# A change to a kernel

A Trainium2 kernel in raw Bass. Each change is traced through the code before it is run; then its result is given, and at the end why.

## The inputs

From the reference program:

~~~python
kernel_name = 'mk_gnn_preln_d4_gnn_r8_bb0fb2'
~~~

The reference program's inputs, by name, type and shape:

~~~text
x: float32 [6250, 128]
src: int32 [100000]
dst: int32 [100000]
edge_attr_128: float32 [100000, 128]
L0_gnn_W: float32 [128, 128]
L0_gnn_att_src: float32 [128]
L0_gnn_att_dst: float32 [128]
L0_gnn_bias: float32 [128]
L1_gnn_Wq: float32 [4, 128, 128]
L1_gnn_Wk: float32 [4, 128, 128]
L1_gnn_gamma: float32 [512]
L1_gnn_beta: float32 [512]
L1_gnn_Wr: float32 [512, 128]
L1_gnn_br: float32 [512]
L1_gnn_Wo: float32 [128, 512]
L1_gnn_bo: float32 [128]
L2_gnn_W_node: float32 [128, 128]
L2_gnn_b_node: float32 [128]
L2_gnn_W_e1: float32 [128, 128]
L2_gnn_b_e1: float32 [128]
L2_gnn_W_e2: float32 [128, 128]
L2_gnn_b_e2: float32 [128]
L2_gnn_W_fc1: float32 [128, 128]
L2_gnn_b_fc1: float32 [128]
L2_gnn_W_fc2: float32 [128, 128]
L2_gnn_b_fc2: float32 [128]
L3_gnn_W1: float32 [128, 256]
L3_gnn_b1: float32 [256]
L3_gnn_W2: float32 [256, 128]
L3_gnn_b2: float32 [128]
~~~

## The kernel

This version passes the check below. Parts that the changes do not touch are left out, as marked.

~~~python
from contextlib import ExitStack
import numpy as np
import concourse.bass as bass
from concourse import mybir
P = 128
C = 8
RING = 4
RING0 = 16
ROUND, GATHERED = 5, 3
IN_SETUP, IN_TABLES, IN_MAXIMA = 14, 30, 20
W_NARROW = 16
CW = 128
# ... lines 13 to 29 left out
ds = bass.ds
# ... lines 31 to 36 left out
class Chain:
    def __init__(self, eng, sem, before=0):
        self.eng, self.sem, self.before, self.n = eng, sem, before, 0
# ... lines 40 to 43 left out
    def wait(self):
        self.eng.wait_ge(self.sem, self.before + self.n)
# ... lines 46 to 54 left out
    semaphore = nc.alloc_semaphore(name)
# ... lines 56 to 146 left out
def slabs(k):
    edges = [k.NG * n // 4 for n in range(5)]
    return [(first, last) for first, last in zip(edges[:-1], edges[1:]) if last > first]
def slab_of(k, g):
    return next(n for n, (first, last) in enumerate(slabs(k)) if first <= g < last)
def load_x(sp, k, m, x_from, x_loaded):
    for n, (first, last) in enumerate(slabs(k)):
        cols = slice(first * G4, last * G4)
        sp.dma_start(m.x[:, cols, :], x_from.rearrange("(n p) d -> p n d", p=P)[:, cols, :]).then_inc(x_loaded[n], 16)
def add_bias(pool, k, m, bias, x_loaded, biased):
    for n, (first, last) in enumerate(slabs(k)):
        pool.wait_ge(x_loaded[n], 16)
        for g in range(first, last):
# ... lines 160 to 165 left out
def norm_phase(nc, k, m, name, table=None, x_from=None, x_to=None, early=None, measured=True, product=None):
    NB, NG = k.NB, k.NG
    every = 6 if product is not None else 3
    by_vector = [g for g in range(NG) if g % every == every - 1]
    by_scalar = [g for g in range(NG) if g not in by_vector]
    with ExitStack() as ctx:
# ... lines 172 to 185 left out
        if product is not None:
# ... lines 187 to 194 left out
        with nc.Block() as block:
            @block.vector
            def _(v):
                if not measured:
                    for n, (first, last) in enumerate(slabs(k)):
                        if x_from is not None:
                            v.wait_ge(x_loaded[n], 16)
                        for g in range(first, last):
# ... lines 203 to 211 left out
                def rows(g):
                    count = by_vector.index(g)
                    if table is not None and g >= 4:
# ... lines 215 to 229 left out
                if product is not None:
# ... lines 231 to 234 left out
                for g in range(NG):
# ... lines 236 to 238 left out
                    if product is not None and g >= 1:
                        give(g - 1)
                if product is not None:
                    give(NG - 1)
                v.wait_ge(t_free, NG)
            if early is not None:
# ... lines 245 to 248 left out
            def _(act):
                if early is not None:
# ... lines 251 to 254 left out
                for g in by_scalar:
                    if g >= 4:
                        act.wait_ge(t_ready, g - 3)
                        if table is not None:
# ... lines 259 to 264 left out
            def _(pe):
                if early is not None:
                    pe.wait_ge(constants, 1)
                def turn(g):
# ... lines 269 to 282 left out
                if product is not None:
                    pe.wait_ge(w_loaded, 32)
                turn(0)
                for g in range(NG):
                    if g + 1 < NG:
                        turn(g + 1)
                    if product is not None:
                        multiply(g)
            @block.sync
            def _(sp):
                if x_from is not None:
                    load_x(sp, k, m, x_from, x_loaded)
                if product is not None:
                    sp.dma_start(w[:], product[0]).then_inc(w_loaded, 16)
                    sp.dma_start(bias[:], product[1].partition_broadcast(P)).then_inc(w_loaded, 16)
                if early is not None:
                    sp.dma_start(m.src_idx[:], k.dram["src_tl"]).then_inc(early.idx_loaded, 16)
                if x_to is not None:
                    sp.dma_start(x_to.rearrange("(n p) d -> p n d", p=P), m.x[:]).then_inc(x_kept, 16)
                if table is not None:
# ... lines 303 to 305 left out
                if product is not None:
# ... lines 307 to 311 left out
                if table is not None:
                    for r in range(4):
                        sp.wait_ge(stored[r], 16 * ((NG - r + 3) // 4))
                if x_to is not None:
# ... lines 316 to 384 left out
def lookup_phase(nc, k, m, s_el, early):
# ... lines 386 to 388 left out
    with ExitStack() as ctx:
# ... lines 390 to 401 left out
        with nc.Block() as block:
# ... lines 403 to 420 left out
            def _(v):
# ... lines 422 to 424 left out
                def make(at):
                    v.wait_ge(place_ready[at.r], 16 * (at.turn + 1))
# ... lines 427 to 465 left out
        rows = [sb(f"rows{n}", [P, TB + 1, P], F32) for n in range(3)]
# ... lines 467 to 545 left out
                    v.wait_ge(turned, 2 * n + 1)
                    v.tensor_copy(m.tl[:, n, 0:GN], t_ps[n][0][:]).then_inc(taken, 1)
                v.wait_ge(taken, 6)
class At:
    def __init__(self, k, w, i, j, ring=RING):
        turn = i + j // ring
        self.w, self.r, self.b = w, j % ring, j % 2
        self.chunk = turn * ring + self.r
        self.n, self.turn, self.pair = self.chunk, turn, turn * (ring // 2) + self.r // 2
        if w is not None:
            self.n = w * k.NC + self.chunk
            self.turn = w * ((k.NC - self.r + ring - 1) // ring) + turn
            self.pair = w * (k.NC // 2) + self.pair
def steps(eng, k, w, count, body, ring=RING):
    full = count // ring
    with eng.Fori(0, full) as i:
        for j in range(ring):
            body(lambda d, i=i, j=j: At(k, w, i, j + d, ring))
    for j in range(count % ring):
        body(lambda d, j=j: At(k, w, full, j + d, ring))
class Item:
    def __init__(self, turn, j):
        self.turn = turn + j // 4
        self.n, self.r, self.b = turn * 4 + j, j % 4, j % 2
def skewed(eng, count, place, slots):
    full = max(0, (count - 4) // 4)
    def ends(first, last):
        for i in range(first, last):
            for offset, body in slots:
                if 0 <= i + offset < count:
                    body(place(0, i + offset))
    ends(-2, 2)
    if full:
        with eng.Fori(0, full) as turn:
            for i in range(2, 6):
                for offset, body in slots:
                    body(place(turn, i + offset))
    ends(2 + 4 * full, count + 2)
def over_chunks(eng, k, wide, body, ring=RING):
    if not wide:
        steps(eng, k, None, k.NC, lambda at: body(at(0)), ring)
    else:
        with eng.Fori(0, k.NW) as w:
            steps(eng, k, w, k.NC, lambda at: body(at(0)))
def over_chunks_lagged(eng, k, wide, first, second, per_window=None, ring=RING):
    def both(at):
        first(at(1))
        second(at(0))
    def run(w, ring):
        first(At(k, w, 0, 0, ring))
        steps(eng, k, w, k.NC - 1, both, ring)
        second(At(k, w, 0, k.NC - 1, ring))
    if not wide:
        run(None, ring)
    else:
        with eng.Fori(0, k.NW) as w:
            run(w, RING)
            per_window(w)
def both_paths(eng, m, path):
    narrow = eng.value_load(m.narrow_i[:], min_val=0, max_val=1)
    with eng.If(narrow != 0):
        path(False)
    with eng.Else():
        path(True)
def bases_of(eng, nc, k, table, chunk, w, most=None):
    if w is not None:
        return [w * CW] * C
    _, values = nc.values_load_multi_w_load_instructions(
        table[0:1, ds(chunk * C, C)], engines=(eng.engine,), min_val=0, max_val=k.N - 1 if most is None else most,
        skip_runtime_bounds_check_because="setup_phase bounds the bases, and takes this path only where the others fit")
    return values
def chunk_window(eng, k, m, at):
    if at.w is not None:
        return at.w * CW
    return eng.value_load(m.base_i[0:1, ds(at.chunk * C, 1)], min_val=0, max_val=k.N - 1)
def tile_windows(eng, nc, k, m, at):
    return [0] * C if at.w is not None else bases_of(eng, nc, k, m.rel_i, at.chunk, None, CW - W_NARROW)
def clear_bank(pe, m, bank, cols):
    pe.matmul(bank[:, 0:cols], m.zeros[:], m.zeros[:].unsqueeze(1).to_broadcast([1, cols // P, P]), start=True, stop=False)
def gather_chunk(pool, rows, idx, arrived, table):
# ... lines 626 to 631 stand in the diff
    pool.tensor_copy(m.idx[b][:, 0:count * C], m.src_idx[:, ds(turn * (RING * C), count * C)]).then_inc(ready, 1)
def early_semaphores(nc, name):
    early = Names()
    early.gathered = [nc.alloc_semaphore(f"{name}gathered{r}") for r in range(RING)]
    early.idx_ready = nc.alloc_semaphore(name + "idx_ready")
    early.idx_seen = nc.alloc_semaphore(name + "idx_seen")
    early.all = early.gathered + [early.idx_ready, early.idx_seen]
    return early
def early_rows(nc, name, rows, begun):
    early = Names()
    early.rows, early.begun = rows, begun
    early.gathered = [nc.alloc_semaphore(f"{name}gathered{r}") for r in range(len(rows))]
    early.idx_loaded, early.dst_loaded = nc.alloc_semaphore(name + "idx_loaded"), nc.alloc_semaphore(name + "dst_loaded")
    early.all = early.gathered + [early.idx_loaded, early.dst_loaded]
    return early
def gather_straight(pool, k, m, early, table, first, count):
    for n in range(first, min(first + count, len(early.rows) * C)):
        pool.indirect_dma_start(early.rows[n // C][:, n % C, :], None, table,
                                bass.IndirectOffsetOnAxis(ap=m.src_idx[:, n:n + 1], axis=0)).then_inc(early.gathered[n // C], 16)
def first_turn(pool, k, m, early, table):
    copy_indices(pool, m, 0, 0, turn_size(k, 0), early.idx_ready)
# ... lines 653 to 659 stand in the diff
    if s.early is not None:
        for landed in s.early.gathered:
            pool.wait_ge(landed, 16 * C)
            pool.sem_inc(s.idx_seen, 1)
    def chunk_rows(at):
        idx = m.idx[0][:, at.r * C:(at.r + 1) * C]
        pool.wait_ge(s.rows_free[at.r], at.turn + 1)
        pool.sem_inc(s.idx_seen, 1)
        pool.tensor_copy(idx, m.src_idx[:, ds(at.chunk * C, C)]).then_inc(s.idx_ready, 1)
        pool.wait_ge(s.idx_ready, at.n + 1)
        pool.sem_inc(s.idx_seen, 1)
        gather_chunk(pool, m.rows[at.r], idx, s.gathered_w[at.r], table)
    over_chunks(pool, k, True, chunk_rows)
def gather_in_order(pool, k, m, s, table):
    first = 0 if s.early is None else 1
    idx_ready = s.idx_ready if s.early is None else s.early.idx_ready
    turns = -(-k.NC // RING)
    def one_turn(turn, b, count, ahead):
        pool.wait_ge(idx_ready, turn + 1)
        pool.sem_inc(s.idx_seen, 1)
        for r in range(count):
            pool.wait_ge(s.rows_free[r], turn + 1)
# ... lines 682 to 688 stand in the diff
    if loops:
        with pool.Fori(0, loops) as i:
            for n in range(2):
                one_turn(i * 2 + first + n, (first + n) % 2, RING, RING)
    for turn in range(first + 2 * loops, turns):
        one_turn(turn, turn % 2, turn_size(k, turn), turn_size(k, turn + 1))
def gather_long_ring(pool, k, m, s, table):
    ring = len(s.rows)
    turns = -(-k.NC // ring)
    size = lambda turn: min(ring, k.NC - turn * ring)
    def copy(turn, b, count):
        pool.tensor_copy(s.idx[b][:, 0:count * C], m.src_idx[:, ds(turn * (ring * C), count * C)]).then_inc(s.idx_ready, 1)
    def one_turn(turn, b, count, following):
        pool.wait_ge(s.idx_ready, turn)
        pool.sem_inc(s.idx_seen, 1)
        for r in range(count):
            pool.wait_ge(s.rows_free[r], turn + 1)
# ... lines 706 to 712 stand in the diff
        for n in range(2):
            one_turn(i * 2 + 1 + n, n, ring, ring)
    for turn in range(1 + 2 * loops, turns):
        one_turn(turn, (turn - 1) % 2, size(turn), size(turn + 1) if turn + 1 < turns else 0)
def gather_program(pool, k, m, s, table, wide):
    (gather_by_window if wide else gather_in_order)(pool, k, m, s, table)
def arrived(s, at):
    return (s.gathered if at.w is None else s.gathered_w)[at.r]
def edge_resources(nc, m, ctx, name, onehots=2, early=None, onehot_width=CW):
    sb = lambda n, s, d: ctx.enter_context(nc.sbuf_tensor(name + n, s, d))
    sem = lambda n: new_semaphore(nc, m, name + n)
    s = Names()
    s.early = early
    s.rows = m.rows if onehot_width == CW else early.rows
    s.onehot_wide = None
    s.onehot = [sb(f"onehot{b}", [P, C * onehot_width], F32) for b in range(onehots)]
    s.rows_free = [sem(f"rows_free{b}") for b in range(len(s.rows))]
    s.gathered = [sem(f"gathered{b}") for b in range(RING)] if early is None else early.gathered
    s.gathered_w = s.gathered if early is None else [sem(f"gathered_w{b}") for b in range(RING)]
    s.idx_ready, s.idx_seen = sem("idx_ready"), sem("idx_seen")
    s.agg_ready, s.agg_free, s.added = sem("agg_ready"), sem("agg_free"), sem("added")
    s.chain = sem("chain")
    return s, sb, sem
def onehot_view(s, wide, b):
    W = CW if wide else W_NARROW
    if wide and s.onehot_wide is not None:
        return s.onehot_wide[b].rearrange("p (t w) -> p t w", w=W)
    at = s.onehot[b] if len(s.onehot) == 2 else s.onehot[0]
    first = b * C * W if len(s.onehot) == 1 and not wide else 0
    return at[:, first:first + C * W].rearrange("p (t w) -> p t w", w=W)
def onehot_of(v, m, s, chunk, w, b):
    W = W_NARROW if w is None else CW
    view = onehot_view(s, w is not None, b)
    nodes = (m.iota_f if w is None else m.iota_w)[:, 0:W]
    where = m.place_f[:, ds(chunk * C, C)]
    return view, v.tensor_tensor(view, nodes.unsqueeze(1).to_broadcast([P, C, W]),
                                 where.unsqueeze(2).to_broadcast([P, C, W]), ALU.is_equal)
def next_window(v, m, chain, w):
    v.tensor_scalar(m.iota_w[:], m.iota_w[:], float(CW), None, ALU.add).then_inc(chain, 1)
    v.wait_ge(chain, w + 1)
def attention_edges(nc, k, m, acc, ad, early):
    STEPS = C + 7
    with ExitStack() as ctx:
        s, sb, sem = edge_resources(nc, m, ctx, "e0_", early=early, onehot_width=W_NARROW)
        wide_part = lambda first, count: m.more[:, first * C * CW:(first + count) * C * CW]
        s.onehot_wide = [wide_part(b, 1) for b in range(2)]
        masked_of = {False: sb("masked", [P, C * W_NARROW], F32)[:], True: wide_part(2, 1)}
        ade = sb("ade", [P, C], F32)
        uv = sb("uv", [P, 2, C], F32)
        diff = sb("diff", [P, C], F32)
        pl = [sb(f"pl{b}", [P, C, 2], F32) for b in range(2)]
        weights_of = {False: [sb(f"weights{b}", [P, C * 2 * W_NARROW], F32)[:] for b in range(2)],
                      True: [wide_part(3 + 2 * b, 2) for b in range(2)]}
        agg = [ctx.enter_context(nc.psum_tensor(f"e0_agg{n}", [P, 512], F32)) for n in range(2)]
        diff_ready, p_ready, weights_ready = sem("diff_ready"), sem("p_ready"), sem("weights_ready")
        windows, cleared = sem("windows"), sem("cleared")
        s.idx = [sb(f"idx{b}", [P, len(s.rows) * C], I32) for b in range(2)]
        with nc.Block() as block:
            @block.gpsimd
            def _(pool):
                gather_straight(pool, k, m, early, k.table[0], early.begun, len(s.rows) * C)
                both_paths(pool, m, lambda wide: gather_by_window(pool, k, m, s, k.table[0]) if wide
                           else gather_long_ring(pool, k, m, s, k.table[0]))
            @block.scalar
            def _(act):
                def p_of(at):
                    n, chunk, w, b = at.n, at.chunk, at.w, at.b
                    act.wait_ge(diff_ready, n + 1)
                    act.activation(pl[b][:, :, 0], diff[:], ACT.Exp).then_inc(p_ready, 1)
                clear_by_scalar(act, m, acc[:, 1, :]).then_inc(cleared, 1)
                both_paths(act, m, lambda wide: over_chunks(act, k, wide, p_of, RING if wide else len(s.rows)))
            @block.vector
            def _(v):
                for free in s.rows_free:
                    v.sem_inc(free, 1)
                v.sem_inc(s.agg_free, 2)
                v.memset(acc[:, 0, :], 0.0).then_inc(cleared, 1)
                v.wait_ge(cleared, 2)
                def path(wide):
                    W = CW if wide else W_NARROW
                    weights = weights_of[wide]
                    if wide:
                        for landed in early.gathered:
# ... lines 796 to 831 left out
            def _(pe):
                def path(wide):
                    W = CW if wide else W_NARROW
                    weights = weights_of[wide]
                    def sums(at):
# ... lines 837 to 839 left out
                        pe.wait_ge(arrived(s, at), (at.turn + 1) * 16 * C)
# ... lines 841 to 847 left out
                        ins.then_inc(s.agg_ready, 1)
                    over_chunks(pe, k, wide, sums, RING if wide else len(s.rows))
                both_paths(pe, m, path)
def reset_windows(v, m, chain):
    v.tensor_copy(m.iota_w[:], m.iota_f[:]).then_inc(chain, 1)
    v.wait_ge(chain, 1)
class Round:
    def __init__(self, number, half, static):
        self.n, self.b, self.half, self.static = number, number % 2 if static else None, half, static
def rounds_of(k):
    count = k.NC // ROUND
    return count, k.NC - count * ROUND
def over_rounds(eng, k, body):
    count, rest = rounds_of(k)
    assert count >= 4 and rest <= GATHERED
    loops = (count - 3) // 2
    for n in range(2):
        body(Round(n, 0, True))
    with eng.Fori(0, loops) as i:
        for b in range(2):
            at = Round(i * 2 + 2 + b, i + 1, False)
            at.b = b
            body(at)
    for n in range(2 + 2 * loops, count):
        body(Round(n, n // 2, True))
def mixed_sum_edges(nc, k, m, name, table):
    NB, NC = k.NB, k.NC
    COLS = NB * W_NARROW
    PART = COLS // 2
    L = 2 * C
    HOTS = 4
    GATHER = GATHERED
    rounds, rest = rounds_of(k)
    slab = [NB * n // 4 for n in range(5)]
    shares = [NB * 3 * n // (L - 1) for n in range(L)]
    with ExitStack() as ctx:
        sb = lambda n, s, d: ctx.enter_context(nc.sbuf_tensor(name + n, s, d))
        sem = lambda n: new_semaphore(nc, m, name + n)
        ps = lambda n, s: ctx.enter_context(nc.psum_tensor(name + n, s, F32))
        s = Names()
        acc = m.hT
        s.early, s.onehot_wide = None, None
        more = [sb(f"rows{n}", [P, C, P], F32) for n in range(2 * GATHER - RING)]
        s.rows = m.rows
        slots = m.rows + more
        counts = [sb(f"counts{b}", [P, NB, L * W_NARROW], BF16) for b in range(2)]
        nodes = sb("nodes", [P, 3, NB, P], BF16)
        whole = counts[1][:].rearrange("p n w -> p (n w)").bitcast(F32).rearrange("p (n d) -> p n d", d=P)
        low, key = sb("low", [P, k.T], F32), sb("key", [P, k.T], F32)
        whole_no = counts[0][:].rearrange("p n w -> p (n w)").bitcast(I32)[:, 0:k.T]
        valid = counts[0][:].rearrange("p n w -> p (n w)").bitcast(F32)[:, k.T:2 * k.T]
        number = sb("number", [P, COLS], F16)
        number_i = counts[1][:].rearrange("p n w -> p (n w)").bitcast(I32)[:, 0:COLS]
        number_b = sb("number_b", [P, P], BF16)
        low_hot = [sb(f"low_hot{n}", [P, P], BF16) for n in range(HOTS)]
        key_hot = [sb(f"key_hot{n}", [P, COLS], BF16) for n in range(HOTS)]
        place_hot = [sb(f"place_hot{n}", [P, C * W_NARROW], F32) for n in range(2)]
        s.onehot = [counts[b][:].rearrange("p n w -> p (n w)").bitcast(F32)[:, 0:C * CW] for b in range(2)]
        idx = [sb(f"idx{b}", [P, GATHER * C], I32) for b in range(2)]
        agg = [ps(f"agg{n}", [P, 512]) for n in range(2)]
        out_ps = [ps(f"out{n}", [P, 512]) for n in range(2)]
        count_ps = [ps(f"count{n}", [P, 2, 512]) for n in range(2)]
        s.rows_free = [sem(f"rows_free{b}") for b in range(len(slots))]
        s.gathered = [sem(f"gathered{b}") for b in range(len(slots))]
        s.gathered_w = s.gathered
        s.idx_ready, s.idx_seen = sem("idx_ready"), sem("idx_seen")
        s.agg_ready, s.agg_free, s.added = sem("agg_ready"), sem("agg_free"), sem("added")
        onehot_ready, start, windows = sem("onehot_ready"), sem("start"), sem("windows")
        number_ready, whole_loaded, keys = sem("number_ready"), sem("whole_loaded"), sem("keys")
        hot_ready, counted, count_free, products = sem("hot_ready"), sem("counted"), sem("count_free"), sem("products")
        placed_ready, window_added, part_ready, part_left = sem("placed_ready"), sem("window_added"), sem("part_ready"), sem("part_left")
        with nc.Block() as block:
            @block.sync
            def _(sp):
                sp.wait_ge(number_ready, 2)
                sp.dma_start(whole, table.rearrange("(n p) d -> p n d", p=P)).then_inc(whole_loaded, 16)
                sp.wait_ge(whole_loaded, 16)
            @block.gpsimd
            def _(pool):
                pool.iota(number_i, [[1, COLS]], base=0, channel_multiplier=0).then_inc(number_ready, 1)
# ... lines 928 to 943 stand in the diff
                        for j in range(GATHER):
                            pool.wait_ge(s.gathered[GATHER * b + j], (at.half + at.b) * (16 * C))
                            pool.sem_inc(s.idx_seen, 1)
                    pool.tensor_copy(idx[b][:, 0:count * C], m.src_idx[:, ds((at.n + 1) * (ROUND * C), count * C)]).then_inc(s.idx_ready, 1)
                def narrow():
                    def body(at):
                        gather_round(at)
                        if not (at.static and at.n == 0):
                            last = at.static and at.n == rounds - 1
                            copy_next(at, rest if last else GATHER)
                    over_rounds(pool, k, body)
                    b, half = rounds % 2, rounds // 2
                    pool.wait_ge(s.idx_ready, rounds - 1)
                    pool.sem_inc(s.idx_seen, 1)
                    for j in range(rest):
# ... lines 959 to 965 stand in the diff
                def narrow():
                    act.wait_ge(whole_loaded, 16)
                    def split(n):
                        part, q = n // 4, n % 4
                        if part:
                            act.wait_ge(part_left, n - 3)
                        rows = slice(slab[q], slab[q + 1])
                        act.activation(nodes[:, part, rows, :].rearrange("p n d -> p (n d)"),
                                       whole[:, rows, :].rearrange("p n d -> p (n d)"), ACT.Copy).then_inc(part_ready, 1)
                    def body(at):
                        first = at.static and at.n == 0
                        if at.static and at.n == 1:
                            act.wait_ge(part_left, 12)
                        if not (at.static and at.n < 2):
                            act.wait_ge(products, at.n - 1)
                        for t in range(L):
                            if first and t < 12:
                                split(t)
                            act.wait_ge(counted, at.n * L + t + 3)
                            act.activation(counts[at.b][:, :, t * W_NARROW:(t + 1) * W_NARROW].rearrange("p (h n) w -> p h n w", h=2),
                                           count_ps[t % 2][:, :, 0:PART].rearrange("p h (n w) -> p h n w", w=W_NARROW),
                                           ACT.Copy).then_inc(count_free, 1)
                    over_rounds(act, k, body)
                both_paths(act, m, lambda wide: None if wide else narrow())
            @block.vector
            def _(v):
                for free in s.rows_free:
                    v.sem_inc(free, 1)
                v.sem_inc(s.agg_free, 2)
                reset_windows(v, m, start)
                v.wait_ge(number_ready, 1)
                v.tensor_copy(number[:], number_i).then_inc(number_ready, 1)
                v.tensor_copy(number_b[:], m.iota_f[:]).then_inc(keys, 1)
                v.wait_ge(number_ready, 2)
                def wide_path():
                    def make(at):
                        onehot_of(v, m, s, at.chunk, at.w, at.b)[1].then_inc(onehot_ready, 1)
                    def add(at):
                        window = acc[:, ds(chunk_window(v, k, m, at), CW)]
                        v.wait_ge(s.agg_ready, at.n + 1)
                        v.tensor_tensor(window, window, agg[at.b][:, 0:CW], ALU.add).then_inc(s.added, 1)
                        v.wait_ge(s.added, at.n + 1)
                        v.sem_inc(s.agg_free, 1)
                        v.sem_inc(s.rows_free[at.r], 1)
                    v.wait_ge(whole_loaded, 16)
                    over_chunks_lagged(v, k, True, make, add, lambda w: next_window(v, m, windows, w))
                def narrow():
                    ch = Chain(v, keys, 1)
                    ch.step(v.tensor_scalar(whole_no, m.src_idx[:], P - 1, None, ALU.bitwise_and))
                    ch.step(v.tensor_copy(low[:], whole_no))
                    ch.step(v.tensor_scalar(whole_no, m.src_idx[:], 7, None, ALU.logical_shift_right))
                    ch.step(v.tensor_copy(key[:], whole_no))
                    ch.step(v.scalar_tensor_tensor(key[:], key[:], float(W_NARROW), m.place_f[:], ALU.mult, ALU.add))
                    ch.step(v.tensor_scalar(valid, m.place_f[:], float(W_NARROW), None, ALU.is_lt))
                    ch.step(v.scalar_tensor_tensor(key[:], key[:], 1.0, valid, ALU.add, ALU.mult))
                    ch.step(v.tensor_scalar(key[:], key[:], -1.0, None, ALU.add))
                    def leave(n):
                        part, q = n // 4, n % 4
                        v.wait_ge(part_ready, n + 1)
                        rows = slice(slab[q], slab[q + 1])
                        v.tensor_tensor(whole[:, rows, :], whole[:, rows, :], nodes[:, part, rows, :], ALU.subtract).then_inc(part_left, 1)
                    def hots(at, t):
                        tile = at.n * (ROUND * C) + GATHER * C + t
                        v.wait_ge(counted, 1 if at.static and at.n * L + t < HOTS - 2 else at.n * L + t + 3 - HOTS)
                        q = t % HOTS
                        v.tensor_scalar(low_hot[q][:], number_b[:], low[:, ds(tile, 1)], None, ALU.is_equal).then_inc(hot_ready, 1)
                        v.tensor_scalar(key_hot[q][:], number[:], key[:, ds(tile, 1)], None, ALU.is_equal).then_inc(hot_ready, 1)
                    def make(n, b, j):
                        chunk = n * ROUND + j
                        v.tensor_tensor(place_hot[b][:].rearrange("p (t w) -> p t w", w=W_NARROW),
                                        m.iota_f[:, 0:W_NARROW].unsqueeze(1).to_broadcast([P, C, W_NARROW]),
                                        m.place_f[:, ds(chunk * C, C)].unsqueeze(2).to_broadcast([P, C, W_NARROW]),
                                        ALU.is_equal).then_inc(placed_ready, 1)
                    def add(n, b, parity, j):
                        g = n * GATHER + j
                        base = v.value_load(m.base_i[0:1, ds((n * ROUND + j) * C, 1)], min_val=0, max_val=k.N - 1)
                        window = acc[:, ds(base, CW)]
                        v.wait_ge(s.agg_ready, g + 1)
                        v.tensor_tensor(window, window, agg[parity][:, 0:CW], ALU.add).then_inc(s.added, 1)
                        v.wait_ge(s.added, g + 1)
# ... lines 1046 to 1092 left out
            def _(pe):
                def wide_path():
                    def sums(at):
# ... lines 1096 to 1098 left out
                        pe.wait_ge(arrived(s, at), (at.turn + 1) * 16 * C)
# ... lines 1100 to 1105 left out
                def narrow():
                    def sums(n, half, b, j):
# ... lines 1108 to 1111 left out
                        pe.wait_ge(s.gathered[r], (half + 1) * (16 * C))
                        pe.wait_ge(placed_ready, g + 1)
                        for t in range(C):
                            ins = pe.matmul(agg[parity][:, ds(rel[t], W_NARROW)], slots[r][:, t, :],
# ... lines 1116 to 1125 left out
                    def multiply(n, b, first, last):
                        for i in range(first, last):
# ... lines 1128 to 1160 left out
def filter_edges(nc, k, m, acc):
    E = C * P
    SETUP = 15
    with ExitStack() as ctx:
# ... lines 1165 to 1181 left out
        def walk(eng, wide, slots, per_window=None):
            if not wide:
                skewed(eng, k.NC, lambda turn, j: At(k, None, turn, j), slots)
            else:
                with eng.Fori(0, k.NW) as w:
                    skewed(eng, k.NC, lambda turn, j: At(k, w, turn, j), slots)
                    if per_window:
                        per_window(w)
        with nc.Block() as block:
# ... lines 1191 to 1204 left out
            def _(pe):
# ... lines 1206 to 1210 left out
                def path(wide):
                    W = CW if wide else W_NARROW
# ... lines 1213 to 1261 left out
            def _(v):
# ... lines 1263 to 1282 left out
                def path(wide):
# ... lines 1284 to 1289 left out
                    def to_messages(at):
# ... lines 1291 to 1295 left out
                        v.wait_ge(arrived(s, at), (at.turn + 1) * 16 * C)
# ... lines 1297 to 1311 left out
def softmax_edges(nc, k, m, acc, shift_row, top, den, early):
    SHIFTS = 10
    with ExitStack() as ctx:
# ... lines 1315 to 1339 left out
        def shape(wide):
            W = CW if wide else W_NARROW
# ... lines 1342 to 1348 left out
        with nc.Block() as block:
# ... lines 1350 to 1384 left out
            def _(pe):
                def path(wide):
                    W, G, per = shape(wide)
                    windows_of = lambda at: tile_windows(pe, nc, k, m, at)
                    def turn_rows(at):
                        pe.wait_ge(arrived(s, at), (at.turn + 1) * 16 * C)
# ... lines 1391 to 1394 left out
                    def products(at, rel, between=None):
                        pe.wait_ge(key_ready[at.b], 16 * (at.pair + 1))
                        for g in range(per):
                            pe.wait_ge(x_free, at.n * per + g + 1)
                            to = x_ps[(at.b * per + g) % 2]
                            for q in range(G):
                                t = g * G + q
                                if t == C // 2 and between is not None:
# ... lines 1403 to 1780 left out
def softmax_output(nc, k, m, acc, factor):
# ... lines 1782 to 1784 left out
    with ExitStack() as ctx:
# ... lines 1786 to 1806 left out
        with nc.Block() as block:
# ... lines 1808 to 1895 left out
            def _(v):
# ... lines 1897 to 1915 left out
                def scale(g, between):
# ... lines 1917 to 1920 left out
                    if between is not None:
# ... lines 1922 to 1951 left out
                for g in range(NG):
                    before = (lambda: to_x(g - 1)) if g >= 1 else None
                    if g + 1 < NG:
                        group(g + 1, before)
                    elif before is not None:
                        before()
# ... lines 1958 to 1961 left out
def filter_output(nc, k, m, acc):
    NG = k.NG
    with ExitStack() as ctx:
# ... lines 1965 to 1973 left out
        with nc.Block() as block:
# ... lines 1975 to 1985 left out
            def _(pe):
                pe.wait_ge(loaded, 64)
                def first(g):
# ... lines 1989 to 1999 left out
                first(0)
                first(1)
                for g in range(NG):
                    if g + 2 < NG:
                        first(g + 2)
# ... lines 2005 to 2047 left out
def perceptron_output(nc, k, m, x_to):
    with ExitStack() as ctx:
# ... lines 2050 to 2056 left out
        with nc.Block() as block:
# ... lines 2058 to 2069 left out
            def _(pe):
                pe.wait_ge(loaded, 64)
                pe.sem_inc(mid_ready, 4)
                def first(at):
# ... lines 2074 to 2086 left out
                skewed(pe, k.NG, Item, [(1, first), (0, second)])
# ... lines 2088 to 2109 left out
def build(nc, k):
# ... lines 2111 to 2117 left out
    with ExitStack() as whole:
        m.src_idx = sbuf(whole, "src_idx", [P, k.T], I32)
# ... lines 2120 to 2130 left out
        m.rows = [sbuf(whole, f"rows{b}", [P, C, P]) for b in range(RING)]
        m.idx = [sbuf(whole, f"idx{b}", [P, RING * C], I32) for b in range(2)]
        m.hT = sbuf(whole, "hT", [P, k.NP])
        m.stats = m.rows[2][:, 0:G4, :].rearrange("p t d -> p (t d)")[:, 0:6 * k.NB].rearrange("p (n c) -> p n c", c=6)
        with ExitStack() as layer:
# ... lines 2136 to 2142 left out
            with ExitStack() as first:
                m.iota_i, m.part_i = sbuf(first, "iota_i", [P, P], I32), sbuf(first, "part_i", [P, 1], I32)
# ... lines 2145 to 2147 left out
                m.src_hi, m.as_part = sbuf(first, "src_hi", [P, k.T]), sbuf(first, "as_part", [P, 3, k.NB], BF16)
# ... lines 2149 to 2152 left out
                s_el = sbuf(first, "s_el", [P, k.T])
                m.dst_here, m.dst_beside = sbuf(first, "dst_here", [P, k.T], I32), sbuf(first, "dst_beside", [P, 2, k.T], I32)
# ... lines 2155 to 2163 left out
        early = early_semaphores(nc, "g1_")
# ... lines 2165 to 2192 left out
def kernel(**inputs):
# ... lines 2194 to 2239 left out
    k.table = [nc.dram_tensor(f"table{n}", (NP, P), F32).ap() for n in range(4)]
# ... lines 2241 to 2243 left out
~~~

## The check

Each version is built for the chip and then run in the instruction-level simulator with its race detector on. The run must end, and the outputs must be finite and agree with the reference within bounds. A version can fail by a data race, a semaphore race, a deadlock, NaN or inf, wrong values, a read of memory that it has not written, or a refusal by the build. The simulator fills memory that was never written with NaN and refuses most reads of bytes that still belong to an earlier tile. The race detector takes semaphore waits and drains, with what follows from them, as order. Queue order serves between TensorE's matmuls and transposes, except in the row-tile case below; on another engine it does not order a compute instruction's write after an earlier compute instruction's read, whatever the distance. It also counts as data races, when nothing orders them, two engines on one PSUM bank and 32-partition quadrant, reads included; two matmuls from different row tiles of one tiling mode into one bank and quadrant; and two Pool instructions in which different Q7 cores both read or both write the same 16 partitions, the cores being counted from each operand's start partition. A wait on an engine's compute instruction covers its earlier compute instructions. Most reads of SBUF or PSUM bytes last written under another tensor's name are refused, padding included.

## Change 1, to the kernel above

~~~diff
--- before.py
+++ after.py
@@ -626,6 +626,13 @@
     for t in range(C):
         pool.indirect_dma_start(rows[:, t, :], None, table, bass.IndirectOffsetOnAxis(ap=idx[:, t:t + 1], axis=0)
                                 ).then_inc(arrived, 16)
+def gather_paced(pool, rows, idx, arrived, table, turn, seen, before=None):
+    for t in range(C):
+        if t == C // 2 and before is not None:
+            pool.wait_ge(before, (turn + 1) * (16 * C))
+            pool.sem_inc(seen, 1)
+        pool.indirect_dma_start(rows[:, t, :], None, table, bass.IndirectOffsetOnAxis(ap=idx[:, t:t + 1], axis=0)
+                                ).then_inc(arrived, 16)
 def turn_size(k, turn):
     return max(0, min(RING, k.NC - turn * RING))
 def copy_indices(pool, m, turn, b, count, ready):
@@ -653,7 +660,8 @@
     pool.wait_ge(early.idx_ready, 1)
     pool.sem_inc(early.idx_seen, 1)
     for r in range(turn_size(k, 0)):
-        gather_chunk(pool, m.rows[r], m.idx[0][:, r * C:(r + 1) * C], early.gathered[r], table)
+        gather_paced(pool, m.rows[r], m.idx[0][:, r * C:(r + 1) * C], early.gathered[r], table, 0, early.idx_seen,
+                     early.gathered[r - 1] if r else None)
     if turn_size(k, 1):
         copy_indices(pool, m, 1, 1, turn_size(k, 1), early.idx_ready)
 def gather_by_window(pool, k, m, s, table):
@@ -682,7 +690,8 @@
             pool.sem_inc(s.idx_seen, 1)
             if r == count - 1 and ahead:
                 copy_indices(pool, m, turn + 1, 1 - b, ahead, idx_ready)
-            gather_chunk(pool, m.rows[r], m.idx[b][:, r * C:(r + 1) * C], s.gathered[r], table)
+            gather_paced(pool, m.rows[r], m.idx[b][:, r * C:(r + 1) * C], s.gathered[r], table, turn, s.idx_seen,
+                         s.gathered[r - 1] if r else None)
     if first == 0:
         copy_indices(pool, m, 0, 0, turn_size(k, 0), idx_ready)
     loops = max(0, (k.NC // RING - 1 - first) // 2)
@@ -706,7 +715,8 @@
             pool.sem_inc(s.idx_seen, 1)
             if r == count - 1 and following:
                 copy(turn + 1, 1 - b, following)
-            gather_chunk(pool, s.rows[r], s.idx[b][:, r * C:(r + 1) * C], s.gathered[r], table)
+            gather_paced(pool, s.rows[r], s.idx[b][:, r * C:(r + 1) * C], s.gathered[r], table, turn, s.idx_seen,
+                         s.gathered[r - 1] if r else None)
     copy(1, 0, size(1))
     loops = max(0, (turns - 3) // 2)
     with pool.Fori(0, loops) as i:
@@ -928,16 +938,17 @@
                 def gather_round(at):
                     for j in range(GATHER):
                         r = GATHER * at.b + j
+                        before = s.gathered[r - 1] if j else None
                         pool.wait_ge(s.rows_free[r], at.half + 1)
                         pool.sem_inc(s.idx_seen, 1)
                         if at.static and at.n < 2:
                             first = (at.n * ROUND + j) * C
-                            gather_chunk(pool, slots[r], m.src_idx[:, first:first + C], s.gathered[r], table)
+                            gather_paced(pool, slots[r], m.src_idx[:, first:first + C], s.gathered[r], table, at.half, s.idx_seen, before)
                         else:
                             if j == 0:
                                 pool.wait_ge(s.idx_ready, at.n - 1)
                                 pool.sem_inc(s.idx_seen, 1)
-                            gather_chunk(pool, slots[r], idx[at.b][:, j * C:(j + 1) * C], s.gathered[r], table)
+                            gather_paced(pool, slots[r], idx[at.b][:, j * C:(j + 1) * C], s.gathered[r], table, at.half, s.idx_seen, before)
                 def copy_next(at, count):
                     b = 1 - at.b
                     if not (at.static and at.n < 3):
@@ -959,7 +970,8 @@
                         r = GATHER * b + j
                         pool.wait_ge(s.rows_free[r], half + 1)
                         pool.sem_inc(s.idx_seen, 1)
-                        gather_chunk(pool, slots[r], idx[b][:, j * C:(j + 1) * C], s.gathered[r], table)
+                        gather_paced(pool, slots[r], idx[b][:, j * C:(j + 1) * C], s.gathered[r], table, half, s.idx_seen,
+                                     s.gathered[r - 1] if j else None)
                 both_paths(pool, m, lambda wide: gather_by_window(pool, k, m, s, table) if wide else narrow())
             @block.scalar
             def _(act):
~~~

### Trace

**Step 1. The hunks in order.**
- Hunk 1 adds `gather_paced`: eight indirect gathers, with one wait on `before` and one `sem_inc(seen, 1)` ahead of tile 4.
- Hunk 2, `first_turn`: `m.rows[r]`, `m.idx[0]`, `early.gathered[r]`, turn 0, `early.idx_seen`, before = `early.gathered[r - 1]`.
- Hunk 3, `gather_in_order`: `m.rows`, `m.idx[b]`, `s.gathered`, `turn`, `s.idx_seen`.
- Hunk 4, `gather_long_ring`: `s.rows`, `s.idx[b]`, `s.gathered`, `turn`.
- Hunk 5, `gather_round` of `mixed_sum_edges`: `slots[r]`, `at.half`, static and looped rounds.
- Hunk 6, the rest of the same walk: `half`, `b`.

No buffer, shape or bank is new.

**Step 2. Does `gather_paced` still do what `gather_chunk` did?** The loop `for t in range(C)` issues t = 0..7 with the same destination `rows[:, t, :]`, the same offset column `idx[:, t:t + 1]` and the same `.then_inc(arrived, 16)`. Its total per chunk is 8 × 16 = 128 = `16 * C`, so the consumers' `pe.wait_ge(arrived(s, at), (at.turn + 1) * 16 * C)` keep their counts. At t = 4 there is a wait for `(turn + 1) * 128`. The parameter `arrived` hides the later function of that name, but inside the helper only the semaphore is wanted. Calls pass six to eight positional arguments in the order `pool, rows, idx, arrived, table, turn, seen, before`; each call in the diff matches this order.

**Step 3. Hunk 2, by hand.** With four chunks, r = 0 has before = None and issues eight DMAs on `gathered[0]`. For r = 1, four DMAs are issued on `gathered[1]`, then Pool waits `gathered[0] >= 128`. All eight DMAs of r = 0 were issued earlier on the same queue, and none needs anything later from Pool. The Trainium skill's DMA page says a transfer's semaphore gets the full 16 only when all its data has landed, and that an intermediate sum over several transfers does not identify which landed. Here 128 is the sum of all eight transfers, so it can be met only by all of them. r = 2 and r = 3 wait on `gathered[1]` and `gathered[2]` alike. Then `copy_indices(pool, m, 1, 1, ...)` writes `m.idx[1]`, which these gathers do not read. There is no stall here.

**Step 4. Who consumes `idx_seen`?** The new increments raise `early.idx_seen` by three and `s.idx_seen` by up to three per turn. Would a waiter now pass early? In the printed lines each use is `pool.sem_inc(s.idx_seen, 1)` directly after a wait; no printed line waits on it. It belongs to `early.all` with the others. The lines that clear or reuse `early.all` are left out. On the printed code the value has no reader, and every increment of it comes from Pool.

**Step 5. Hunk 3 counts.** With early, `first = 1` and `s.gathered = early.gathered`, which holds 128 each from `first_turn`. Turn 1, r = 1 waits `gathered[0] >= (1+1)*128 = 256`: 128 from turn 0 and 128 just issued. Without early, `first = 0` and turn 0 waits 128 on fresh semaphores. In the loop, `turn = i * 2 + first + n`; i = 3, n = 1, first = 1 gives turn 8 and the bound 1152, after nine gathers of 128. The last turn has `count = turn_size(k, turn)`, perhaps 2; r = 1 then waits on `gathered[0]`, which that turn did gather. Can increments of a later turn blur the wait? The next gather into `rows[r-1]` is issued by Pool after this wait in its own program, so the count cannot exceed the bound when the wait runs.

**Step 6. Does the middle wait close a cycle with PE or Vector?** Before chunk r, Pool waits `rows_free[r] >= turn + 1`. The new wait needs only the DMA completion of chunk r-1. Its DMAs have no waits of their own, for the skill says DMA engines do not wait on semaphores; the wait sits on the issuing sequencer. So the new wait always ends. The half chunk of r already issued is written to a slot whose release was awaited. Consumers wait for the full 128 multiple and so never see a half chunk.

**Step 7. Index tiles.** At r = count-1, `copy_indices(... 1 - b ...)` still precedes the gathers of the last chunk. Its target was last read by turn-1's gathers. Their release still comes through `rows_free[r] >= turn + 1`, awaited for every r up to count-1 before the copy. `idx[b]` in use is not rewritten until the next turn. The new wait falls after the copy, so it removes no ordering.

**Step 8. Hunk 4.** `gather_straight` covers the first `len(rows)*C` tiles on `early.gathered[n // C]`, from `early.begun` onwards after an earlier part; its sum is 128 per slot. Turn 1, r = 1 bounds `gathered[0]` by 256. In the loop the call is `one_turn(i * 2 + 1 + n, n, ring, ring)`; turn 5 has bound 768 = 6 × 128. `early_rows` makes `len(rows)` semaphores, so `s.gathered[r - 1]` exists for every r up to ring-1. `early_rows` has no `idx_seen`, but this hunk passes `s.idx_seen`, created by `edge_resources`.

**Step 9. Hunk 5.** r = 3·b + j, and `before` is None for j = 0, so r-1 stays in the same parity group: for b = 1, r = 4 waits on 3 and r = 5 on 4. Round 0: half 0, bound 128 on slots 0 and 1. Round 1: half 0, slots 3 and 4, bound 128. Loop i = 0: rounds 2 and 3 have half 1, bound 256, the second use of each slot. A late static round has n // 2; round 8 has half 4 and bound 640, its fifth use. `at.b` is set to a Python integer before `body(at)`, so the subscript is legal. For a looped round `at.half` is `i + 1`; the expression `(turn + 1) * (16 * C)` has the form already used on Pool by `(at.half + at.b) * (16 * C)` in `copy_next`, so the wait takes a register value.

Does `copy_next` clash? It waits on the other parity's semaphores at the previous round's count, which no later Pool increment has passed.

**Step 10. Hunk 6.** rounds = 9 gives b = 1, half = 4. Slots 3.. were used by rounds 1, 3, 5, 7, so four times; the rest is the fifth use and the bound is 640. rounds = 10 gives b = 0, half = 5, the sixth use of slots 0.., bound 768. `rest <= GATHERED` keeps r within the six slots.

**Step 11. Wide path and clears.** `gather_by_window` keeps `gather_chunk`; its `pool.wait_ge(landed, 16 * C)` still meets 128 from the early gathers. A wait added on Pool stands before Pool's end of block, and the same gathers were already awaited by consumers. Where the clears stand is left out, which leaves a small uncertainty.

**Step 12. Weighing.** No fault was found. The riskiest new access is Pool's wait on `s.gathered[r - 1]` inside loops; `(turn + 1) * (16 * C)`, equal to everything issued so far on that semaphore, closes it. Least certain is the unseen handling of `idx_seen` and the semaphore clears. The forecast is that the version should pass.

Verdict before the run: it passes the check (chance of passing: 90 in 100).

### Result

The version passed the check. It also gave the right result on a Trainium2 chip.

## Why change 1 passed

A near version failed with a semaphore race:

~~~text
SemaphoreRace: Pool (I-1997) waits for semaphore $100 g0_gathered0 >= 160, which can be met by Pool (I-1982) (incremented it to 144), Pool (I-1985) (incremented it to 160) and also by Pool (I-1988) (incremented it to 176), Pool (I-1991) (incremented it to 192): on hardware the wait may pass after either.
~~~

From that version to this one:

~~~diff
--- before.py
+++ after.py
@@ -629,9 +629,6 @@
 def gather_paced(pool, rows, idx, arrived, table, turn, seen, before=None):
     for t in range(C):
-        if t % 2 == 0 and t >= 4:
-            pool.wait_ge(arrived, turn * (16 * C) + 16 * (t - 2))
-            pool.sem_inc(seen, 1)
-        elif t % 2 == 0 and before is not None:
-            pool.wait_ge(before, turn * (16 * C) + 16 * (C - 2 + t))
+        if t == C // 2 and before is not None:
+            pool.wait_ge(before, (turn + 1) * (16 * C))
             pool.sem_inc(seen, 1)
         pool.indirect_dma_start(rows[:, t, :], None, table, bass.IndirectOffsetOnAxis(ap=idx[:, t:t + 1], axis=0)
~~~

Each gather has its own `.then_inc(arrived, 16)`, and eight share one semaphore per chunk. The dangerous place is the new wait on such a shared semaphore: where nothing orders the transfers among themselves, a threshold below everything issued so far can be met by several sets of them.

This version waits with `pool.wait_ge(before, (turn + 1) * (16 * C))`. When Pool reaches it, all eight gathers of the preceding chunk are issued, so the count can reach exactly that bound and only when every one has landed. Pool issues the next gather on that semaphore later in its own program, after the wait. In the first turn the bound is 128, in the next 256.

The near version waited on the semaphore being filled: `turn * (16 * C) + 16 * (t - 2)`. With turn 1 and t = 4 that is 128 + 32 = 160, the message's value. Four gathers had been issued by then (I-1982, I-1985, I-1988, I-1991), which raise the count to 144, 160, 176 and 192, so any two could satisfy it.

The rule comes from the message. The DMA skill page agrees: two DMAs sharing a semaphore can fill a count before the earlier one has landed. The new wait also adds no cycle, since the previous chunk's gathers are already issued and DMA engines do not wait on semaphores.

The trace in hindsight. The forecast was right. Steps 3 and 5 decided it: 128 is the sum of all eight transfers, and the count cannot exceed the bound when the wait runs.

Step 2 is false in "Calls pass six to eight positional arguments": every `gather_paced` call in the diff passes eight. Step 4's "up to three per turn" fits `gather_in_order`, with RING of 4. For the long ring the figure is one less than `len(s.rows)`, a length that is not printed. Step 4's "It belongs to `early.all`" holds for `early.idx_seen` only: `s.idx_seen` is made with `sem("idx_seen")` and stands in no printed list. Step 6's wait on `rows_free[r]` is not in `first_turn`, which waits on `early.idx_ready` and, through `gather_paced`, on `early.gathered[r - 1]`. Step 7's "The new wait falls after the copy" holds for the last chunk of a turn; the waits in the chunks before it precede the copy, which removes no ordering either.

The other counts (256, 1152, 768, 640) recompute correctly. Step 11 left the clears of the semaphores open, and step 4 the unseen uses of `idx_seen`; the run shows no fault from either in this version.

To carry over. When a wait is added on a semaphore that several DMAs increment, check that each increment which its threshold does not count is ordered after the wait or after the increments that it counts. A threshold equal to everything issued on that semaphore by then, with later increments issued only after the wait, meets this.
